# A change to a kernel

A Trainium2 kernel in raw Bass. Each change is traced through the code before it is run; then its result is given, and at the end why.

## The inputs

The reference program's inputs, by name, type and shape:

~~~text
x: float32 [6250, 128]
src: int32 [100000]
dst: int32 [100000]
edge_attr_16: float32 [100000, 16]
L0_gnn_Wq: float32 [128, 128]
L0_gnn_Wk: float32 [128, 128]
L0_gnn_Wv: float32 [128, 128]
L0_gnn_W0: float32 [128, 128]
L0_gnn_ln1_g: float32 [128]
L0_gnn_ln1_b: float32 [128]
L0_gnn_fc1_w: float32 [128, 512]
L0_gnn_fc1_b: float32 [512]
L0_gnn_fc2_w: float32 [512, 128]
L0_gnn_fc2_b: float32 [128]
L0_gnn_ln2_g: float32 [128]
L0_gnn_ln2_b: float32 [128]
L1_gnn_req_emb: float32 [1, 16]
L1_gnn_W1f: float32 [160, 128]
L1_gnn_b1f: float32 [128]
L1_gnn_W2f: float32 [128, 128]
L1_gnn_b2f: float32 [128]
L1_gnn_W1b: float32 [160, 128]
L1_gnn_b1b: float32 [128]
L1_gnn_W2b: float32 [128, 128]
L1_gnn_b2b: float32 [128]
L1_gnn_Wu: float32 [128, 128]
L1_gnn_bu: float32 [128]
L1_gnn_eps: float32 [1]
~~~

## The kernel

This version passes the check below. Parts that the changes do not touch are left out, as marked.

~~~python
from contextlib import ExitStack
import concourse.bass as bass
from concourse import mybir
F32 = mybir.dt.float32
BF16 = mybir.dt.bfloat16
I32 = mybir.dt.int32
ALU = mybir.AluOpType
ACT = mybir.ActivationFunctionType
AX_X = mybir.AxisListType.X
ds = bass.ds
P = 128
N = 6250
D = 128
E = 100000
H = 8
DH = D // H
FF = 512
FC = FF // P
EA = 16
HALF = E // 2
EPS = 1e-5
BIG = 1e30
NT = 125
TILES = N // NT
GRP = 5
GROUPS = TILES // GRP
assert TILES * NT == N and GROUPS * GRP == TILES
G = 4
CH = G * P
VT = 2 * TILES
BASE1 = -(-(HALF + CH) // CH) * CH
END1 = BASE1 + HALF
CP = 32
AW = DH + 1
RW = H * AW
LW = D + 1
U = 6
LAG = 4
TR, TC = 88, 3
TE = TR * TC
ITERS = -(-((E + (CH - 1) * (TILES + 1)) // CH + LAG) // U)
assert ITERS * U + LAG <= TE
MAGIC = 1.5 * 2 ** 23
BASE = 8
EP, EQ = 125, 400
def gnn_kernel(nc, x, src, dst, ea, wq, wk, wv, w0, ln1g, ln1b, fc1w, fc1b, fc2w, fc2b, ln2g, ln2b,
               req, w1f, b1f, w2f, b2f, w1b, b1b, w2b, b2b, wu, bu, eps, out):
    with ExitStack() as ctx:
        def dram(name, shape, dt):
            return nc.dram_tensor(name, shape, dt, kind="Internal").ap()
        def sb(name, shape, dt=F32):
            return ctx.enter_context(nc.sbuf_tensor(name, shape, dt))
        def sem(name):
            return ctx.enter_context(nc.semaphore(name))
# ... lines 55 to 66 left out
        xs = sb("xs", [P, TILES * D])
        ident = sb("ident", [P, P])
# ... lines 69 to 74 left out
        w0_sb = sb("w0_sb", [P, D])
        fc1_sb = sb("fc1_sb", [P, FF])
        fc2_sb = sb("fc2_sb", [P, FC, D])
        fc1b_sb = sb("fc1b_sb", [P, FC])
        rows = sb("rows", [P, 5, D])
        w1x = sb("w1x", [P, 2 * D])
# ... lines 81 to 91 left out
        eps_ln = sb("eps_ln", [P, 1])
# ... lines 93 to 99 left out
        ARENA = 38000
        arena = sb("arena", [P, ARENA])
        top = [0]
        def carve(n, start=None):
            if start is not None:
                top[0] = start
            a = arena[:, top[0]:top[0] + n]
            top[0] += n
            assert top[0] <= ARENA, top[0]
            return a
        PENW = CH + 8
        acc0 = carve((TILES + 1) * RW, 0)
# ... lines 112 to 157 left out
        spos = carve(VT)
        hotv = carve(VT)
        col = carve(8 * TC)
        tbe = carve(16 * 2 + 12)
        av = carve(GRP * D, (TILES + 1) * RW)
        rden = carve(GRP * H)
        nT = carve(GRP * P)
        res = carve(GRP * D)
        h1 = carve(GRP * D)
        h1c = carve(GRP * D)
        ffT = carve(FC * GRP * P)
        stats = carve(GRP * 6)
        mv = carve(GRP * 2)
        sd = carve(GRP)
        rs = carve(GRP)
        yst = carve(GRP * 2 * D)
        acc1 = carve((VT + 1) * LW, 0)
        late = max(top[0], (TILES + 1) * RW + 17000)
        con1 = carve(3 * G * LW, late)
        eaT = carve(2 * P)
        deg3 = carve(GRP * 3)
# ... lines 179 to 182 left out
        dcol1 = carve(U * G)
        idx1 = carve(U * G).bitcast(I32)
        late_end = top[0]
        aT = carve(GRP * P * 3, late_end - (U * G * D + U * CH + 2 * CH + U * P + 2 * U * G))
        degT = carve(GRP * P)
        fin = carve(GRP * D)
        fstats = carve(GRP * 6)
        fmv = carve(GRP * 2)
        fsd = carve(GRP)
        frs = carve(GRP)
        fout = carve(GRP * D)
        fx = carve(3 * GRP * D)
        ps = ctx.enter_context(nc.psum_tensor("ps", [P, 8 * 512], F32))
        def bank(b, n=1):
            return ps[:, b * 512:(b + n) * 512]
        s_zero = sem("s_zero"); s_const = sem("s_const"); s_pool = sem("s_pool")
# ... lines 199 to 207 left out
        l_ix = [sem(f"l_ix{k}") for k in range(U)]
        l_g = [sem(f"l_g{k}") for k in range(U)]
        l_hot = sem("l_hot"); l_kq = sem("l_kq"); l_kt = sem("l_kt"); l_kc = sem("l_kc"); l_prod = sem("l_prod"); l_s = sem("l_s")
        l_scr = sem("l_scr"); l_f = sem("l_f"); l_c = sem("l_c"); l_d = sem("l_d"); l_e = sem("l_e")
        l_pv = sem("l_pv"); l_agg = sem("l_agg"); l_acc = sem("l_acc"); l_over = sem("l_over"); l_dcr = sem("l_dcr"); l_rsc = sem("l_rsc"); l_at = sem("l_at"); m_over = sem("m_over")
        n_a = sem("n_a"); n_aTp = sem("n_aTp"); n_aT = sem("n_aT"); n_emb = sem("n_emb")
        n_var = sem("n_var"); n_sd = sem("n_sd"); n_h1 = sem("n_h1"); n_hTp = sem("n_hTp")
        n_hT = sem("n_hT"); n_f1 = sem("n_f1"); n_f1s = sem("n_f1s"); n_f2 = sem("n_f2")
        n_h1c = sem("n_h1c"); n_x1 = sem("n_x1"); n_x1c = sem("n_x1c"); n_xTp = sem("n_xTp"); n_xT = sem("n_xT")
        n_y = sem("n_y"); n_ys = sem("n_ys"); n_yo = sem("n_yo"); n_yfree = sem("n_yfree")
        m_zero = sem("m_zero"); m_pool = sem("m_pool")
        m_ld = [sem(f"m_ld{k}") for k in range(U)]
        m_ix = [sem(f"m_ix{k}") for k in range(U)]
# ... lines 221 to 224 left out
        f_var = sem("f_var"); f_sd = sem("f_sd"); f_out = sem("f_out"); f_dma = sem("f_dma"); f_free = sem("f_free")
# ... lines 226 to 228 left out
        v3 = lambda a, b: a.rearrange("p (b c) -> p b c", b=b)
        def bases(eng, *pairs):
            for s_, lag in pairs:
                eng.sem_inc(s_, BASE - lag)
        def counter(eng, name, start):
            c = eng.alloc_register(name)
            eng.reg_mov(c, start)
            return c
        def linker(eng, s_):
            made = eng.alloc_register("made")
            eng.reg_mov(made, 0)
            def link(ins, apart=False):
                ins.then_inc(s_, 1)
                eng.reg_add(made, made, 1)
                if apart:
                    eng.wait_ge(s_, 1)
                eng.wait_ge(s_, made)
            return link
        @block.sync
        def _(sp):
            for k, w in enumerate((wq, wk, wv)):
                sp.dma_start(wqkv[:, k * D:(k + 1) * D], w).then_inc(s_w, 16)
            sp.wait_ge(s_zero, 1)
            sp.dma_start(v3(xs[:, :], TILES)[0:NT], x.rearrange("(t p) d -> p t d", p=NT)).then_inc(s_x, 16)
            sp.dma_start(v3(dsti, 2)[0:EP], dst_halves).then_inc(s_dst, 16)
            sp.dma_start(v3(srci, 2)[0:EP], src_halves).then_inc(s_dst, 16)
# ... lines 255 to 353 left out
        def _(pool):
# ... lines 355 to 365 left out
            g.affine_select(out=blockones[:, :], in_=blockones[:, :], compare_op=ALU.is_ge, fill=0.0, base=DH - 1,
                            pattern=[[DH, H]], channel_multiplier=-1).then_inc(s_const, 1)
            g.iota(iota_row[:, :], [[1, P]], base=0, channel_multiplier=0, allow_small_or_imprecise_dtypes=True).then_inc(s_const, 1)
            g.iota(iota_col[:, :], [[0, 1]], base=0, channel_multiplier=1, allow_small_or_imprecise_dtypes=True).then_inc(s_const, 1)
# ... lines 370 to 380 left out
            with pool.Fori(0, GROUPS) as i:
                pool.wait_ge(s_q, i + 1)
                g.tensor_copy(xcp, xs[:, ds(i * (GRP * D), GRP * D)]).then_inc(s_xcp, 1)
            g.memset(arena[:, zero0:zero1 - U * kvw], 0.0).then_inc(s_init, 1)
            pool.wait_ge(s_cnt, 1)
# ... lines 386 to 389 left out
            pool.wait_ge(s_ea, 16 * 10)
            g.memset(acc0, 0.0).then_inc(s_init, 1)
            pool.wait_ge(s_qs, GROUPS + 1)
            pool.wait_ge(s_kvo, 16 * GROUPS)
            g.memset(kv[:, (U - 1) * kvw:], 0.0).then_inc(s_kz, 1)
            g.memset(kv[:, (U - 3) * kvw:(U - 1) * kvw], 0.0).then_inc(s_kz, 1)
# ... lines 396 to 413 left out
            pool.wait_ge(l_over, 3)
            g.memset(con1, 1.0).then_inc(m_pool, 1)
            g.memset(eaT, 1.0).then_inc(m_pool, 1)
            g.memset(deg3, 1.0).then_inc(m_pool, 1)
            g.memset(yg, 0.0).then_inc(m_pool, 1)
            g.memset(arena[:, late + 3 * G * LW + 2 * P + GRP * 3 + U * G * D:late_end], 0.0).then_inc(m_pool, 1)
            pool.sem_inc(n_x1c, 1)
            with pool.Fori(0, GROUPS) as i:
                pool.wait_ge(n_h1, i + 1)
                g.tensor_tensor(v3(h1c, GRP), v3(h1, GRP), rows[:, 2:3, :].to_broadcast([P, GRP, D]), ALU.add).then_inc(n_h1c, 1)
                pool.wait_ge(n_x1, i + 1)
                g.tensor_copy(xs[:, ds(i * (GRP * D), GRP * D)], res).then_inc(n_x1c, 1)
            pool.wait_ge(m_pool, 5)
            pool.wait_ge(n_yo, 32 * GROUPS)
            pool.reg_mov(slot_free, BASE - U + 1)
            pool.reg_mov(landed, 16)
            n1 = pool.value_load(iters_sb[0:1, 1:2], min_val=1, max_val=ITERS)
            yg_s = yg.rearrange("p (u g d) -> p u g d", u=U, g=G)
# ... lines 432 to 442 left out
            with pool.Fori(0, GROUPS) as i:
                pool.wait_ge(f_deg, i + 1)
                g.tensor_copy(fx[:, 2 * GRP * D:], xs[:, ds(i * (GRP * D), GRP * D)]).then_inc(f_x, 1)
        @block.scalar
        def _(act):
            a = nc.scalar
            row = lambda t: t.rearrange("(a n) -> a n", a=1)
            act.dma_start(w0_sb[:, :], w0).then_inc(s_w2, 16)
            act.dma_start(fc1_sb[:, :], fc1w).then_inc(s_w2, 16)
            act.dma_start(fc2_sb[:, :, :], fc2w.rearrange("(c p) d -> p c d", p=P)).then_inc(s_w2, 16)
            act.dma_start(fc1b_sb[:, :], fc1b.rearrange("(c p) -> p c", p=P), allow_slow_non_contiguous=True).then_inc(s_w2, 16)
            for k, t in enumerate((ln1g, ln1b, fc2b, ln2g, ln2b)):
                act.dma_start(rows[:, k, :], row(t).to_broadcast([P, D])).then_inc(s_w2, 16)
            for k, (w, b) in enumerate(((w1f, b1f), (w1b, b1b))):
                act.dma_start(w1x[:, k * D:(k + 1) * D], w[0:D, :]).then_inc(s_w2, 16)
                act.dma_start(w1r[:, k * D:(k + 1) * D], w[D + EA:D + 2 * EA, :]).then_inc(s_w2, 16)
                act.dma_start(b1row[:, k * D:(k + 1) * D], row(b)).then_inc(s_w2, 16)
            for k, w in enumerate((w2f, w2b, wu)):
                act.dma_start(w2wu[:, k * D:(k + 1) * D], w).then_inc(s_w2, 16)
            act.dma_start(burow[:, :], row(bu)).then_inc(s_w2, 16)
            act.dma_start(epsc[:, :], row(eps).to_broadcast([P, 1])).then_inc(s_w2, 16)
            act.wait_ge(s_blk, 3)
            for k, w in enumerate((w1f, w1b)):
# ... lines 466 to 472 left out
            with act.Fori(0, GROUPS) as i:
                act.wait_ge(s_xTp, i + 1)
                a.activation(xT, bank(2, 2)[:, 0:GRP * P], ACT.Copy).then_inc(s_xT, 1)
                act.wait_ge(s_kv, i + 1)
                act.wait_ge(s_kvfree, i + 1)
                a.activation(kvst[:, ds((i % 2) * (GRP * 2 * D), GRP * 2 * D)], bank(4, 4)[:, 0:GRP * 2 * D], ACT.Copy).then_inc(s_kvst, 1)
            act.wait_ge(s_wmm, 1)
            a.activation(w2u[:, 0:2 * D], bank(0)[:, 0:2 * D], ACT.Copy).then_inc(s_wcp, 1)
            act.wait_ge(s_wmm, 2)
            a.activation(w1blk[G * EA:G * EA + 1, :].rearrange("p (k g d) -> p k g d", k=2, g=G),
                         bank(1)[G * EA:G * EA + 1, 0:2 * D].rearrange("p (k d) -> p k d", k=2)[:, :, None, :].to_broadcast([1, 2, G, D]),
                         ACT.Copy).then_inc(s_wcp, 1)
            act.wait_ge(s_wmm, 3)
            a.activation(w2u[:, 0:2 * D], bank(2)[:, 0:2 * D], ACT.Copy).then_inc(s_wcp, 1)
            a.activation(dbu[:, :], bank(3)[0:3, 0:D], ACT.Copy).then_inc(s_wcp, 1)
            act.wait_ge(s_init, 3)
            n0 = act.value_load(iters_sb[0:1, 0:1], min_val=1, max_val=ITERS)
# ... lines 490 to 495 left out
            with act.Fori(0, n0) as i:
                for u in range(U):
                    into = act.value_load(tab_sb[0][0:1, ds(4 * (i * U + u) + 2, 1)], min_val=0, max_val=TILES * RW)
                    act.wait_ge(l_ld[u], landed_)
                    a.activation(dcr, v3(dcol, U)[:, u, :], ACT.Identity, bias=nj[0][:, ds(i * U + (u + LAG), 1)]).then_inc(l_dcr, 1)
                    act.wait_ge(l_kt, now)
                    act.wait_ge(l_prod, last_)
                    a.activation(v3(kts, 2)[:, u % 2, :], bank(2 + u % 2), ACT.Copy).then_inc(l_kc, 1)
                    act.wait_ge(l_agg, last_)
                    kp = keep[:, ds(i * U + u, 1)]
                    a.activation(rsc, bank(6 + (u - 4) % 2)[:, 0:H], ACT.Identity, scale=kp, bias=kp).then_inc(l_rsc, 1)
                    act.wait_ge(l_s, now)
                    a.activation(v3(stk, 2)[0:H, (u - 1) % 2, :], bank(4)[0:H, :], ACT.Copy).then_inc(l_scr, 1)
                    act.wait_ge(l_d, now)
                    dps = bank(5)[:, 0:40]
# ... lines 511 to 515 left out
                    a.activation(acc0[:, ds(into, RW)], v3(cur, 2)[:, u % 2, :], ACT.Copy)
                    act.reg_add(last_, last_, 1)
                    act.reg_add(now, now, 1)
                act.reg_add(landed_, landed_, 48)
            a.activation(mark[:, 2:3], eps_ln[:, :], ACT.Copy).then_inc(l_over, 1)
            act.wait_ge(l_over, 3)
            act.sem_inc(n_ys, 1)
            with act.Fori(0, GROUPS) as i:
                act.wait_ge(n_aTp, i + 1)
                a.activation(nT, bank(0, 2)[:, 0:GRP * P], ACT.Copy).then_inc(n_aT, 1)
                act.wait_ge(n_var, 3 * i + 1)
                a.activation(sd, v3(mv, GRP)[:, :, 1], ACT.Sqrt, bias=eps_ln[:, :]).then_inc(n_sd, 1)
                act.wait_ge(n_hTp, i + 1)
                a.activation(nT, bank(0, 2)[:, 0:GRP * P], ACT.Copy).then_inc(n_hT, 1)
                for c in range(FC):
                    act.wait_ge(n_f1, FC * i + (c + 1))
                    a.activation(v3(ffT, FC)[:, c, :], bank(4 + 2 * (c % 2), 2)[:, 0:GRP * P], ACT.Relu,
                                 bias=fc1b_sb[:, c:c + 1]).then_inc(n_f1s, 1)
                for k in (2, 3):
                    act.wait_ge(n_var, 3 * i + k)
                    a.activation(sd, v3(mv, GRP)[:, :, 1], ACT.Sqrt, bias=eps_ln[:, :]).then_inc(n_sd, 1)
                act.wait_ge(n_xTp, i + 1)
                a.activation(nT, bank(0, 2)[:, 0:GRP * P], ACT.Copy).then_inc(n_xT, 1)
                act.wait_ge(n_y, i + 1)
                act.wait_ge(n_yfree, i + 1)
                a.activation(yst, bank(4, 4)[:, 0:GRP * 2 * D], ACT.Copy).then_inc(n_ys, 1)
            act.wait_ge(m_pool, 5)
            bases(act, (m_eT, 0), (m_con, 1))
            n1 = act.value_load(iters_sb[0:1, 1:2], min_val=1, max_val=ITERS)
            hid_s = v3(hid, 2)
            con1_s = con1.rearrange("p (u g w) -> p u g w", u=3, g=G)
            with act.Fori(0, n1) as i:
                for u in range(U):
                    act.wait_ge(m_eTp, i * U + (u + 1 + BASE))
                    a.activation(v3(eaT, 2)[0:G * EA, u % 2, :], bank(4 * (u % 2))[0:G * EA, 0:P], ACT.Copy).then_inc(m_eT, 1)
                    act.wait_ge(m_hid, i * U + (u - 1 + 1 + BASE))
                    act.wait_ge(m_agg, i * U + (u - 4 + 1 + BASE))
                    a.activation(con1_s[:, (u - 1) % 3, :, 0:D], v3(hid_s[:, (u - 1) % 2, :], G), ACT.Relu).then_inc(m_con, 1)
            a.activation(mark[:, 3:4], eps_ln[:, :], ACT.Copy).then_inc(m_over, 1)
            act.wait_ge(m_over, 3)
            act.sem_inc(f_r, 1)
            with act.Fori(0, GROUPS) as i:
                act.wait_ge(f_deg, i + 1)
                a.activation(v3(fx[:, GRP * D:2 * GRP * D], GRP),
                             v3(acc1[:, ds(i * (GRP * LW) + TILES * LW, GRP * LW)], GRP)[:, :, 0:D], ACT.Copy).then_inc(f_b, 1)
                act.wait_ge(f_tp, i + 2)
                a.activation(aT, bank(0, 6)[:, :].rearrange("p (k n) -> p k n", k=3)[:, :, 0:GRP * P], ACT.Copy)
                a.activation(degT[0:3, :], bank(6, 2)[0:3, 0:GRP * P], ACT.Copy).then_inc(f_t, 1)
                act.wait_ge(f_o, i + 1)
                a.activation(fin, bank(0, 2)[:, 0:GRP * D], ACT.Relu).then_inc(f_r, 1)
                act.wait_ge(f_var, i + 1)
                a.activation(fsd, v3(fmv, GRP)[:, :, 1], ACT.Sqrt, bias=eps_ln[:, :]).then_inc(f_sd, 1)
        @block.tensor
        def _(pe):
            mm = nc.tensor.matmul
            tp = nc.tensor.transpose
            pe.wait_ge(s_const, 8)
            pe.wait_ge(s_bank, 1)
# ... lines 574 to 589 left out
            pe.wait_ge(s_cnt, 1)
            pe.wait_ge(s_kvst, GROUPS + 1)
            mm(bank(7)[:, 0:VT], ones[0:EP, :], cnt[0:EP, 0:VT]).then_inc(s_seg, 1)
            pe.wait_ge(s_w2, 16 * (9 + 6 + 5 + 8 + 3))
            pe.wait_ge(s_blk, 7)
            pe.wait_ge(s_qs, GROUPS + 1)
            for k in range(2):
                last = tp(bank(0)[:, k * D:(k + 1) * D], w2wu[:, k * D:(k + 1) * D], ident[:, :])
# ... lines 598 to 605 left out
            mm(bank(3)[0:3, 0:D], b2col[:, :], w2wu[:, 2 * D:3 * D], start=True, stop=False)
            mm(bank(3)[0:3, 0:D], sel3[:, :], burow[:, :], start=False, stop=True).then_inc(s_wmm, 1)
            pe.wait_ge(s_init, 3)
            pe.wait_ge(s_wcp, 4)
# ... lines 610 to 618 left out
            with pe.Fori(0, n0) as i:
                for u in range(U):
# ... lines 621 to 632 left out
                    pe.wait_ge(l_scr, last_)
                    mm(bank(4)[0:H, :], blockones[:, :], v3(prod, 2)[:, (u - 1) % 2, :]).then_inc(l_s, 1)
                    pe.wait_ge(l_c, now)
                    pe.wait_ge(l_e, last_)
# ... lines 637 to 641 left out
                    mm(dps[0:1, G * H:G * H + H], ucar[0:CP + H, w:w + 1], minus[:, :], start=True, stop=False)
                    mm(dps[0:1, G * H:G * H + H], both[:, 0, 0:1], minus_low[:, :], start=False, stop=True).then_inc(l_d, 1)
                    pe.wait_ge(l_pv, now)
                    pe.wait_ge(l_acc, last_)
# ... lines 646 to 651 left out
                    last.then_inc(l_agg, 1)
                    pe.reg_add(last_, last_, 1)
                    pe.reg_add(now, now, 1)
                pe.reg_add(landed_, landed_, 16 * G)
            mm(bank(1)[0:1, 0:1], ones[:, 0:1], ones[:, 0:1]).then_inc(l_over, 1)
            pe.wait_ge(l_over, 3)
            with pe.Fori(0, GROUPS) as i:
                pe.wait_ge(n_a, i + 1)
                for t in range(GRP):
                    last = tp(bank(0, 2)[:, t * P:(t + 1) * P], av[:, t * D:(t + 1) * D], ident[:, :])
                last.then_inc(n_aTp, 1)
                pe.wait_ge(n_aT, i + 1)
                for t in range(GRP):
                    last = mm(bank(2, 2)[:, t * D:(t + 1) * D], nT[:, t * P:(t + 1) * P], w0_sb[:, :])
                last.then_inc(n_emb, 1)
                pe.wait_ge(n_h1, i + 1)
                for t in range(GRP):
                    last = tp(bank(0, 2)[:, t * P:(t + 1) * P], h1[:, t * D:(t + 1) * D], ident[:, :])
                last.then_inc(n_hTp, 1)
                pe.wait_ge(n_hT, i + 1)
                pe.wait_ge(n_ys, i + 1)
                for c in range(FC):
                    if c >= 2:
                        pe.wait_ge(n_f1s, FC * i + (c - 1))
                    for a0, a1 in ((0, 512), (512, GRP * P)):
                        last = mm(bank(4 + 2 * (c % 2), 2)[:, a0:a1], fc1_sb[:, c * P:(c + 1) * P], nT[:, a0:a1])
                    last.then_inc(n_f1, 1)
                pe.wait_ge(n_f1s, FC * i + FC)
                for t in range(GRP):
                    for c in range(FC):
                        last = mm(bank(2, 2)[:, t * D:(t + 1) * D], v3(ffT, FC)[:, c, t * P:(t + 1) * P], fc2_sb[:, c, :],
                                  start=(c == 0), stop=(c == FC - 1))
                last.then_inc(n_f2, 1)
                pe.wait_ge(n_x1, i + 1)
                for t in range(GRP):
                    last = tp(bank(0, 2)[:, t * P:(t + 1) * P], res[:, t * D:(t + 1) * D], ident[:, :])
                last.then_inc(n_xTp, 1)
                pe.wait_ge(n_xT, i + 1)
                for t in range(GRP):
                    last = mm(bank(4, 4)[:, t * 2 * D:(t + 1) * 2 * D], nT[:, t * P:(t + 1) * P], w1x[:, :])
                last.then_inc(n_y, 1)
            pe.wait_ge(m_pool, 5)
            pe.wait_ge(n_ys, GROUPS + 1)
            bases(pe, (m_eTp, 0), (m_u, 1), (m_agg, 2))
            n1 = pe.value_load(iters_sb[0:1, 1:2], min_val=1, max_val=ITERS)
            con1_s = con1.rearrange("p (u g w) -> p u g w", u=3, g=G)
            hot1 = s1.rearrange("p (u g n) -> p u g n", u=U, g=G)
            with pe.Fori(0, n1) as i:
                for u in range(U):
# ... lines 701 to 703 left out
                    pe.wait_ge(m_eT, i * U + (u - 2 + 1 + BASE))
                    tp(bank(4 * (u % 2))[:, 0:P], v3(eat, U)[:, u, :], ident[:, :]).then_inc(m_eTp, 1)
                    pe.wait_ge(m_eT, i * U + (u - 1 + 1 + BASE))
                    pe.wait_ge(m_hid, i * U + (u - 3 + 1 + BASE))
                    mm(bank(1 + (u - 1) % 2), v3(eaT, 2)[0:G * EA + 1, (u - 1) % 2, :], w1blk[:, ds(way, CH)]).then_inc(m_u, 1)
                    pe.wait_ge(m_con, i * U + (u - 2 + 1 + BASE))
                    pe.wait_ge(m_acc, i * U + (u - 4 + 1 + BASE))
# ... lines 711 to 713 left out
                    last.then_inc(m_agg, 1)
            mm(bank(7)[0:1, 0:1], ones[:, 0:1], ones[:, 0:1]).then_inc(m_over, 1)
            pe.wait_ge(m_over, 3)
            pe.sem_inc(f_tp, 1)
# ... lines 718 to 735 left out
        def _(dve):
            v = nc.vector
            tt, ts = v.tensor_tensor, v.tensor_scalar
            link = linker(dve, s_dv)
            v.memset(xs[96:P, :], 0.0).then_inc(s_zero, 1)
            v.memset(ps[:, :], 0.0).then_inc(s_bank, 1)
            v.memset(w1blk[:, :], 0.0).then_inc(s_blk, 1)
# ... lines 743 to 851 left out
            link(ts(epsc[:, :], epsc[:, :], 1.0, None, ALU.add))
            ts(w2u[:, 2 * D:3 * D], w2wu[:, 2 * D:3 * D], epsc[:, :], None, ALU.mult).then_inc(s_wu, 1)
            dve.wait_ge(s_wu, 1)
            dve.wait_ge(s_init, 3)
# ... lines 856 to 864 left out
            F, SC = v3(fmx, 2), v3(stk, 2)
            con_s, cur_s = v3(contrib, 2), v3(cur, 2)
            with dve.Fori(0, n0) as i:
                for u in range(U):
# ... lines 869 to 872 left out
                    tt(v3(prod, 2)[:, (u - 1) % 2, :].rearrange("d (p g) -> d p g", g=G),
                       bank((u - 1) % 2).rearrange("d (p g) -> d p g", g=G),
                       v3(kts, 2)[:, (u - 1) % 2, :].rearrange("d (g p) -> d p g", g=G), ALU.mult).then_inc(l_prod, 1)
                    w = (u - 2) % 2
                    dve.wait_ge(l_scr, last_)
# ... lines 878 to 890 left out
                    tt(rows_[:, :, :, 0:DH], kv_s[:, (u - 3) % U, :, D:2 * D].rearrange("p g (h w) -> p g h w", h=H),
                       rows_[:, :, :, DH:AW].to_broadcast([P, G, H, DH]), ALU.mult).then_inc(l_pv, 1)
                    dve.wait_ge(l_rsc, last_)
                    dve.wait_ge(l_acc, last_)
                    at = atmp.rearrange("p (h w) -> p h w", h=H)
                    tt(at, cur_s[:, (u + 1) % 2, :].rearrange("p (h w) -> p h w", h=H), rsc[:, :, None].to_broadcast([P, H, AW]), ALU.mult).then_inc(l_at, 1)
                    dve.wait_ge(l_at, last_)
                    tt(cur_s[:, u % 2, :], atmp, bank(6 + (u - 4) % 2)[:, H:H + RW], ALU.add).then_inc(l_acc, 1)
                    dve.reg_add(last_, last_, 1)
                dve.reg_add(landed_, landed_, 48)
            v.memset(mark[:, 0:1], 0.0).then_inc(l_over, 1)
            dve.wait_ge(l_over, 3)
            def normalise(to, t3, var, sdev, got, std_, mv_, sd_, rs_, inc=None):
                for t in range(GRP):
                    last = v.bn_stats(std_[:, t * 6:(t + 1) * 6], t3[:, t, :])
                link(last, apart=True)
                for t in range(GRP):
                    last = v.bn_aggr(mv_[:, 2 * t:2 * t + 2], std_[:, t * 6:(t + 1) * 6])
                last.then_inc(var, 1)
                dve.wait_ge(sdev, got)
                link(v.reciprocal(rs_, sd_))
                for t in range(GRP):
                    last = ts(to[:, t, :], t3[:, t, :], mv_[:, 2 * t:2 * t + 1], rs_[:, t:t + 1], ALU.subtract, ALU.mult)
                return last
            r3, h3, hc3, a4 = v3(res, GRP), v3(h1, GRP), v3(h1c, GRP), av.rearrange("p (t h w) -> p t h w", t=GRP, h=H)
            rowb = lambda k: rows[:, k:k + 1, :].to_broadcast([P, GRP, D])
            rd = rden.rearrange("p (t h) -> p t h", t=GRP)
            with dve.Fori(0, GROUPS) as i:
                sums = acc0[:, ds(i * (GRP * RW), GRP * RW)].rearrange("p (t h w) -> p t h w", t=GRP, h=H)
                xg = v3(xs[:, ds(i * (GRP * D), GRP * D)], GRP)
                link(ts(rd, sums[:, :, :, DH], 1e-9, None, ALU.add))
                link(v.reciprocal(rd, rd))
                tt(a4, sums[:, :, :, 0:DH], rd[:, :, :, None].to_broadcast([P, GRP, H, DH]), ALU.mult).then_inc(n_a, 1)
                dve.wait_ge(n_emb, i + 1)
                dve.wait_ge(n_x1c, i + 1)
                link(tt(r3, xg, v3(bank(2, 2)[:, 0:GRP * D], GRP), ALU.add))
                link(normalise(r3, r3, n_var, n_sd, 3 * i + 1, stats, mv, sd, rs))
                link(tt(r3, r3, rowb(0), ALU.mult))
                tt(h3, r3, rowb(1), ALU.add).then_inc(n_h1, 1)
                dve.wait_ge(n_f2, i + 1)
                dve.wait_ge(n_h1c, i + 1)
                link(tt(r3, hc3, v3(bank(2, 2)[:, 0:GRP * D], GRP), ALU.add))
                link(normalise(r3, r3, n_var, n_sd, 3 * i + 2, stats, mv, sd, rs))
                link(tt(r3, r3, rowb(3), ALU.mult))
                link(tt(r3, r3, rowb(4), ALU.add))
                link(tt(r3, r3, xg, ALU.add))
                normalise(r3, r3, n_var, n_sd, 3 * i + 3, stats, mv, sd, rs).then_inc(n_x1, 1)
            dve.wait_ge(n_y, GROUPS)
            dve.wait_ge(n_x1c, GROUPS + 1)
            dve.wait_ge(n_yo, 32 * GROUPS)
            v.memset(acc1, 0.0).then_inc(m_zero, 1)
            dve.wait_ge(m_zero, 1)
            dve.wait_ge(m_pool, 5)
# ... lines 944 to 946 left out
            with dve.Fori(0, n1) as i:
                for u in range(U):
# ... lines 949 to 960 left out
                    sums = acc1[:, ds(into, LW)]
                    tt(sums, sums, bank(3 + 2 * ((u - 3) % 2))[:, 0:LW], ALU.add).then_inc(m_acc, 1)
            d33, f3, o3 = v3(deg3, GRP), v3(fin, GRP), v3(fout, GRP)
            v.memset(mark[:, 1:2], 0.0).then_inc(m_over, 1)
            dve.wait_ge(m_over, 3)
            with dve.Fori(0, GROUPS) as i:
# ... lines 967 to 969 left out
                    part = v3(acc1[:, ds(i * (GRP * LW) + k * TILES * LW, GRP * LW)], GRP)
                    v.tensor_copy(d33[:, :, k:k + 1], part[:, :, D:LW])
                v.tensor_copy(v3(fx[:, 0:GRP * D], GRP), v3(acc1[:, ds(i * (GRP * LW), GRP * LW)], GRP)[:, :, 0:D]).then_inc(f_deg, 1)
                dve.wait_ge(f_r, i + 2)
                link(tt(f3, f3, xg, ALU.add))
                dve.wait_ge(f_free, i + 1)
                normalise(o3, f3, f_var, f_sd, i + 1, fstats, fmv, fsd, frs).then_inc(f_out, 1)
_INS = ['x', 'src', 'dst', 'edge_attr_16', 'L0_gnn_Wq', 'L0_gnn_Wk', 'L0_gnn_Wv', 'L0_gnn_W0', 'L0_gnn_ln1_g',
        'L0_gnn_ln1_b', 'L0_gnn_fc1_w', 'L0_gnn_fc1_b', 'L0_gnn_fc2_w', 'L0_gnn_fc2_b', 'L0_gnn_ln2_g', 'L0_gnn_ln2_b',
        'L1_gnn_req_emb', 'L1_gnn_W1f', 'L1_gnn_b1f', 'L1_gnn_W2f', 'L1_gnn_b2f', 'L1_gnn_W1b', 'L1_gnn_b1b',
        'L1_gnn_W2b', 'L1_gnn_b2b', 'L1_gnn_Wu', 'L1_gnn_bu', 'L1_gnn_eps']
_OUTS = [((6250, 128), 'float32')]
def kernel(**inputs):
# ... lines 983 to 988 left out
    for name in _INS:
        a = _np.ascontiguousarray(inputs[name])
        arrays[f"in_{name}_dram"] = a
        args.append(nc.dram_tensor(f"in_{name}_dram", a.shape, _mybir.dt.from_np(a.dtype), kind="ExternalInput").ap())
    for i, (shape, dtype) in enumerate(_OUTS):
        dt = _mybir.dt.from_np(_np.dtype(dtype))
        args.append(nc.dram_tensor(f"out_{i}_dram", shape, dt, kind="ExternalOutput").ap())
    gnn_kernel(nc, *args)
    r = _run(nc, [arrays], core_ids=[0])
    got = tuple(r.results[0][f"out_{i}_dram"] for i in range(len(_OUTS)))
    return got[0]
~~~

## The check

Each version is built for the chip and then run in the instruction-level simulator with its race detector on. The run must end, and the outputs must be finite and agree with the reference within bounds. A version can fail by a data race, a semaphore race, a deadlock, NaN or inf, wrong values, a read of memory that it has not written, or a refusal by the build. The simulator fills memory that was never written with NaN and refuses most reads of bytes that still belong to an earlier tile.

## Change 1, to the kernel above

~~~diff
--- before.py
+++ after.py
@@ -161,15 +161,16 @@
         tbe = carve(16 * 2 + 12)
         av = carve(GRP * D, (TILES + 1) * RW)
         rden = carve(GRP * H)
-        nT = carve(GRP * P)
+        nTa = carve(GRP * P)
+        nTh = carve(GRP * P)
+        nTx = carve(GRP * P)
         res = carve(GRP * D)
+        res2 = carve(GRP * D)
         h1 = carve(GRP * D)
         h1c = carve(GRP * D)
         ffT = carve(FC * GRP * P)
-        stats = carve(GRP * 6)
-        mv = carve(GRP * 2)
-        sd = carve(GRP)
-        rs = carve(GRP)
+        norm1 = [carve(n) for n in (GRP * 6, GRP * 2, GRP, GRP)]
+        norm2 = [carve(n) for n in (GRP * 6, GRP * 2, GRP, GRP)]
         yst = carve(GRP * 2 * D)
         acc1 = carve((VT + 1) * LW, 0)
         late = max(top[0], (TILES + 1) * RW + 17000)
@@ -186,10 +187,7 @@
         aT = carve(GRP * P * 3, late_end - (U * G * D + U * CH + 2 * CH + U * P + 2 * U * G))
         degT = carve(GRP * P)
         fin = carve(GRP * D)
-        fstats = carve(GRP * 6)
-        fmv = carve(GRP * 2)
-        fsd = carve(GRP)
-        frs = carve(GRP)
+        norm3 = [carve(n) for n in (GRP * 6, GRP * 2, GRP, GRP)]
         fout = carve(GRP * D)
         fx = carve(3 * GRP * D)
         ps = ctx.enter_context(nc.psum_tensor("ps", [P, 8 * 512], F32))
@@ -211,7 +209,9 @@
         l_scr = sem("l_scr"); l_f = sem("l_f"); l_c = sem("l_c"); l_d = sem("l_d"); l_e = sem("l_e")
         l_pv = sem("l_pv"); l_agg = sem("l_agg"); l_acc = sem("l_acc"); l_over = sem("l_over"); l_dcr = sem("l_dcr"); l_rsc = sem("l_rsc"); l_at = sem("l_at"); m_over = sem("m_over")
         n_a = sem("n_a"); n_aTp = sem("n_aTp"); n_aT = sem("n_aT"); n_emb = sem("n_emb")
-        n_var = sem("n_var"); n_sd = sem("n_sd"); n_h1 = sem("n_h1"); n_hTp = sem("n_hTp")
+        n_v = [sem(f"n_v{k}") for k in range(3)]
+        n_s = [sem(f"n_s{k}") for k in range(3)]
+        n_h1 = sem("n_h1"); n_hTp = sem("n_hTp")
         n_hT = sem("n_hT"); n_f1 = sem("n_f1"); n_f1s = sem("n_f1s"); n_f2 = sem("n_f2")
         n_h1c = sem("n_h1c"); n_x1 = sem("n_x1"); n_x1c = sem("n_x1c"); n_xTp = sem("n_xTp"); n_xT = sem("n_xT")
         n_y = sem("n_y"); n_ys = sem("n_ys"); n_yo = sem("n_yo"); n_yfree = sem("n_yfree")
@@ -234,6 +234,11 @@
             c = eng.alloc_register(name)
             eng.reg_mov(c, start)
             return c
+        def passes(eng, one_pass):
+            one_pass(0, None)
+            with eng.Fori(0, GROUPS - 1) as i:
+                one_pass(i + 1, i)
+            one_pass(None, GROUPS - 1)
         def linker(eng, s_):
             made = eng.alloc_register("made")
             eng.reg_mov(made, 0)
@@ -417,12 +422,15 @@
             g.memset(deg3, 1.0).then_inc(m_pool, 1)
             g.memset(yg, 0.0).then_inc(m_pool, 1)
             g.memset(arena[:, late + 3 * G * LW + 2 * P + GRP * 3 + U * G * D:late_end], 0.0).then_inc(m_pool, 1)
+            def pool_pass(new, old):
+                if new is not None:
+                    pool.wait_ge(n_h1, new + 1)
+                    g.tensor_tensor(v3(h1c, GRP), v3(h1, GRP), rows[:, 2:3, :].to_broadcast([P, GRP, D]), ALU.add).then_inc(n_h1c, 1)
+                if old is not None:
+                    pool.wait_ge(n_x1, old + 1)
+                    g.tensor_copy(xs[:, ds(old * (GRP * D), GRP * D)], res2).then_inc(n_x1c, 1)
             pool.sem_inc(n_x1c, 1)
-            with pool.Fori(0, GROUPS) as i:
-                pool.wait_ge(n_h1, i + 1)
-                g.tensor_tensor(v3(h1c, GRP), v3(h1, GRP), rows[:, 2:3, :].to_broadcast([P, GRP, D]), ALU.add).then_inc(n_h1c, 1)
-                pool.wait_ge(n_x1, i + 1)
-                g.tensor_copy(xs[:, ds(i * (GRP * D), GRP * D)], res).then_inc(n_x1c, 1)
+            passes(pool, pool_pass)
             pool.wait_ge(m_pool, 5)
             pool.wait_ge(n_yo, 32 * GROUPS)
             pool.reg_mov(slot_free, BASE - U + 1)
@@ -519,26 +527,38 @@
                 act.reg_add(landed_, landed_, 48)
             a.activation(mark[:, 2:3], eps_ln[:, :], ACT.Copy).then_inc(l_over, 1)
             act.wait_ge(l_over, 3)
+            def sqrt(k, at, norm):
+                act.wait_ge(n_v[k], at + 1)
+                a.activation(norm[2], v3(norm[1], GRP)[:, :, 1], ACT.Sqrt, bias=eps_ln[:, :]).then_inc(n_s[k], 1)
+            def relu(new, c):
+                act.wait_ge(n_f1, new * FC + (c + 1))
+                a.activation(v3(ffT, FC)[:, c, :], bank(4 + 2 * (c % 2), 2)[:, 0:GRP * P], ACT.Relu,
+                             bias=fc1b_sb[:, c:c + 1]).then_inc(n_f1s, 1)
+            def act_pass(new, old):
+                if new is not None:
+                    act.wait_ge(n_aTp, new + 1)
+                    a.activation(nTa, bank(0, 2)[:, 0:GRP * P], ACT.Copy).then_inc(n_aT, 1)
+                if old is not None:
+                    sqrt(1, old, norm2)
+                if new is not None:
+                    sqrt(0, new, norm1)
+                    act.wait_ge(n_hTp, new + 1)
+                    a.activation(nTh, bank(0, 2)[:, 0:GRP * P], ACT.Copy).then_inc(n_hT, 1)
+                    relu(new, 0)
+                    relu(new, 1)
+                if old is not None:
+                    sqrt(2, old, norm2)
+                if new is not None:
+                    relu(new, 2)
+                    relu(new, 3)
+                if old is not None:
+                    act.wait_ge(n_xTp, old + 1)
+                    a.activation(nTx, bank(0, 2)[:, 0:GRP * P], ACT.Copy).then_inc(n_xT, 1)
+                    act.wait_ge(n_y, old + 1)
+                    act.wait_ge(n_yfree, old + 1)
+                    a.activation(yst, bank(4, 3)[:, 0:GRP * 2 * D], ACT.Copy).then_inc(n_ys, 1)
             act.sem_inc(n_ys, 1)
-            with act.Fori(0, GROUPS) as i:
-                act.wait_ge(n_aTp, i + 1)
-                a.activation(nT, bank(0, 2)[:, 0:GRP * P], ACT.Copy).then_inc(n_aT, 1)
-                act.wait_ge(n_var, 3 * i + 1)
-                a.activation(sd, v3(mv, GRP)[:, :, 1], ACT.Sqrt, bias=eps_ln[:, :]).then_inc(n_sd, 1)
-                act.wait_ge(n_hTp, i + 1)
-                a.activation(nT, bank(0, 2)[:, 0:GRP * P], ACT.Copy).then_inc(n_hT, 1)
-                for c in range(FC):
-                    act.wait_ge(n_f1, FC * i + (c + 1))
-                    a.activation(v3(ffT, FC)[:, c, :], bank(4 + 2 * (c % 2), 2)[:, 0:GRP * P], ACT.Relu,
-                                 bias=fc1b_sb[:, c:c + 1]).then_inc(n_f1s, 1)
-                for k in (2, 3):
-                    act.wait_ge(n_var, 3 * i + k)
-                    a.activation(sd, v3(mv, GRP)[:, :, 1], ACT.Sqrt, bias=eps_ln[:, :]).then_inc(n_sd, 1)
-                act.wait_ge(n_xTp, i + 1)
-                a.activation(nT, bank(0, 2)[:, 0:GRP * P], ACT.Copy).then_inc(n_xT, 1)
-                act.wait_ge(n_y, i + 1)
-                act.wait_ge(n_yfree, i + 1)
-                a.activation(yst, bank(4, 4)[:, 0:GRP * 2 * D], ACT.Copy).then_inc(n_ys, 1)
+            passes(act, act_pass)
             act.wait_ge(m_pool, 5)
             bases(act, (m_eT, 0), (m_con, 1))
             n1 = act.value_load(iters_sb[0:1, 1:2], min_val=1, max_val=ITERS)
@@ -564,7 +584,7 @@
                 act.wait_ge(f_o, i + 1)
                 a.activation(fin, bank(0, 2)[:, 0:GRP * D], ACT.Relu).then_inc(f_r, 1)
                 act.wait_ge(f_var, i + 1)
-                a.activation(fsd, v3(fmv, GRP)[:, :, 1], ACT.Sqrt, bias=eps_ln[:, :]).then_inc(f_sd, 1)
+                a.activation(norm3[2], v3(norm3[1], GRP)[:, :, 1], ACT.Sqrt, bias=eps_ln[:, :]).then_inc(f_sd, 1)
         @block.tensor
         def _(pe):
             mm = nc.tensor.matmul
@@ -655,41 +675,44 @@
                 pe.reg_add(landed_, landed_, 16 * G)
             mm(bank(1)[0:1, 0:1], ones[:, 0:1], ones[:, 0:1]).then_inc(l_over, 1)
             pe.wait_ge(l_over, 3)
-            with pe.Fori(0, GROUPS) as i:
-                pe.wait_ge(n_a, i + 1)
+            def transposes(src, done):
                 for t in range(GRP):
-                    last = tp(bank(0, 2)[:, t * P:(t + 1) * P], av[:, t * D:(t + 1) * D], ident[:, :])
-                last.then_inc(n_aTp, 1)
-                pe.wait_ge(n_aT, i + 1)
-                for t in range(GRP):
-                    last = mm(bank(2, 2)[:, t * D:(t + 1) * D], nT[:, t * P:(t + 1) * P], w0_sb[:, :])
-                last.then_inc(n_emb, 1)
-                pe.wait_ge(n_h1, i + 1)
-                for t in range(GRP):
-                    last = tp(bank(0, 2)[:, t * P:(t + 1) * P], h1[:, t * D:(t + 1) * D], ident[:, :])
-                last.then_inc(n_hTp, 1)
-                pe.wait_ge(n_hT, i + 1)
-                pe.wait_ge(n_ys, i + 1)
-                for c in range(FC):
-                    if c >= 2:
-                        pe.wait_ge(n_f1s, FC * i + (c - 1))
-                    for a0, a1 in ((0, 512), (512, GRP * P)):
-                        last = mm(bank(4 + 2 * (c % 2), 2)[:, a0:a1], fc1_sb[:, c * P:(c + 1) * P], nT[:, a0:a1])
-                    last.then_inc(n_f1, 1)
-                pe.wait_ge(n_f1s, FC * i + FC)
-                for t in range(GRP):
+                    last = tp(bank(0, 2)[:, t * P:(t + 1) * P], src[:, t * D:(t + 1) * D], ident[:, :])
+                last.then_inc(done, 1)
+            def pe_pass(new, old):
+                if new is not None:
+                    pe.wait_ge(n_a, new + 1)
+                    transposes(av, n_aTp)
+                    pe.wait_ge(n_aT, new + 1)
+                    for t in range(GRP):
+                        last = mm(bank(0, 2)[:, t * D:(t + 1) * D], nTa[:, t * P:(t + 1) * P], w0_sb[:, :])
+                    last.then_inc(n_emb, 1)
+                    pe.wait_ge(n_h1, new + 1)
+                    transposes(h1, n_hTp)
+                    pe.wait_ge(n_hT, new + 1)
+                    pe.wait_ge(n_ys, new if old is not None else 1)
                     for c in range(FC):
-                        last = mm(bank(2, 2)[:, t * D:(t + 1) * D], v3(ffT, FC)[:, c, t * P:(t + 1) * P], fc2_sb[:, c, :],
-                                  start=(c == 0), stop=(c == FC - 1))
-                last.then_inc(n_f2, 1)
-                pe.wait_ge(n_x1, i + 1)
-                for t in range(GRP):
-                    last = tp(bank(0, 2)[:, t * P:(t + 1) * P], res[:, t * D:(t + 1) * D], ident[:, :])
-                last.then_inc(n_xTp, 1)
-                pe.wait_ge(n_xT, i + 1)
-                for t in range(GRP):
-                    last = mm(bank(4, 4)[:, t * 2 * D:(t + 1) * 2 * D], nT[:, t * P:(t + 1) * P], w1x[:, :])
-                last.then_inc(n_y, 1)
+                        if c >= 2:
+                            pe.wait_ge(n_f1s, new * FC + (c - 1))
+                        for a0, a1 in ((0, 512), (512, GRP * P)):
+                            last = mm(bank(4 + 2 * (c % 2), 2)[:, a0:a1], fc1_sb[:, c * P:(c + 1) * P], nTh[:, a0:a1])
+                        last.then_inc(n_f1, 1)
+                    pe.wait_ge(n_f1s, new * FC + FC)
+                    if old is not None:
+                        pe.wait_ge(n_v[1], old + 1)
+                    for t in range(GRP):
+                        for c in range(FC):
+                            last = mm(bank(2, 2)[:, t * D:(t + 1) * D], v3(ffT, FC)[:, c, t * P:(t + 1) * P], fc2_sb[:, c, :],
+                                      start=(c == 0), stop=(c == FC - 1))
+                    last.then_inc(n_f2, 1)
+                if old is not None:
+                    pe.wait_ge(n_x1, old + 1)
+                    transposes(res2, n_xTp)
+                    pe.wait_ge(n_xT, old + 1)
+                    for t in range(GRP):
+                        last = mm(bank(4, 3)[:, t * 2 * D:(t + 1) * 2 * D], nTx[:, t * P:(t + 1) * P], w1x[:, :])
+                    last.then_inc(n_y, 1)
+            passes(pe, pe_pass)
             pe.wait_ge(m_pool, 5)
             pe.wait_ge(n_ys, GROUPS + 1)
             bases(pe, (m_eTp, 0), (m_u, 1), (m_agg, 2))
@@ -900,41 +923,52 @@
                 dve.reg_add(landed_, landed_, 48)
             v.memset(mark[:, 0:1], 0.0).then_inc(l_over, 1)
             dve.wait_ge(l_over, 3)
-            def normalise(to, t3, var, sdev, got, std_, mv_, sd_, rs_, inc=None):
+            def statistics(t3, var, norm):
                 for t in range(GRP):
-                    last = v.bn_stats(std_[:, t * 6:(t + 1) * 6], t3[:, t, :])
+                    last = v.bn_stats(norm[0][:, t * 6:(t + 1) * 6], t3[:, t, :])
                 link(last, apart=True)
                 for t in range(GRP):
-                    last = v.bn_aggr(mv_[:, 2 * t:2 * t + 2], std_[:, t * 6:(t + 1) * 6])
+                    last = v.bn_aggr(norm[1][:, 2 * t:2 * t + 2], norm[0][:, t * 6:(t + 1) * 6])
                 last.then_inc(var, 1)
-                dve.wait_ge(sdev, got)
-                link(v.reciprocal(rs_, sd_))
+            def normalise(to, t3, norm):
+                link(v.reciprocal(norm[3], norm[2]))
                 for t in range(GRP):
-                    last = ts(to[:, t, :], t3[:, t, :], mv_[:, 2 * t:2 * t + 1], rs_[:, t:t + 1], ALU.subtract, ALU.mult)
+                    last = ts(to[:, t, :], t3[:, t, :], norm[1][:, 2 * t:2 * t + 1], norm[3][:, t:t + 1], ALU.subtract, ALU.mult)
                 return last
-            r3, h3, hc3, a4 = v3(res, GRP), v3(h1, GRP), v3(h1c, GRP), av.rearrange("p (t h w) -> p t h w", t=GRP, h=H)
+            r3, q3, h3, hc3, a4 = v3(res, GRP), v3(res2, GRP), v3(h1, GRP), v3(h1c, GRP), av.rearrange("p (t h w) -> p t h w", t=GRP, h=H)
             rowb = lambda k: rows[:, k:k + 1, :].to_broadcast([P, GRP, D])
             rd = rden.rearrange("p (t h) -> p t h", t=GRP)
-            with dve.Fori(0, GROUPS) as i:
-                sums = acc0[:, ds(i * (GRP * RW), GRP * RW)].rearrange("p (t h w) -> p t h w", t=GRP, h=H)
-                xg = v3(xs[:, ds(i * (GRP * D), GRP * D)], GRP)
-                link(ts(rd, sums[:, :, :, DH], 1e-9, None, ALU.add))
-                link(v.reciprocal(rd, rd))
-                tt(a4, sums[:, :, :, 0:DH], rd[:, :, :, None].to_broadcast([P, GRP, H, DH]), ALU.mult).then_inc(n_a, 1)
-                dve.wait_ge(n_emb, i + 1)
-                dve.wait_ge(n_x1c, i + 1)
-                link(tt(r3, xg, v3(bank(2, 2)[:, 0:GRP * D], GRP), ALU.add))
-                link(normalise(r3, r3, n_var, n_sd, 3 * i + 1, stats, mv, sd, rs))
-                link(tt(r3, r3, rowb(0), ALU.mult))
-                tt(h3, r3, rowb(1), ALU.add).then_inc(n_h1, 1)
-                dve.wait_ge(n_f2, i + 1)
-                dve.wait_ge(n_h1c, i + 1)
-                link(tt(r3, hc3, v3(bank(2, 2)[:, 0:GRP * D], GRP), ALU.add))
-                link(normalise(r3, r3, n_var, n_sd, 3 * i + 2, stats, mv, sd, rs))
-                link(tt(r3, r3, rowb(3), ALU.mult))
-                link(tt(r3, r3, rowb(4), ALU.add))
-                link(tt(r3, r3, xg, ALU.add))
-                normalise(r3, r3, n_var, n_sd, 3 * i + 3, stats, mv, sd, rs).then_inc(n_x1, 1)
+            def dve_pass(new, old):
+                xg = lambda at: v3(xs[:, ds(at * (GRP * D), GRP * D)], GRP)
+                if new is not None:
+                    sums = acc0[:, ds(new * (GRP * RW), GRP * RW)].rearrange("p (t h w) -> p t h w", t=GRP, h=H)
+                    link(ts(rd, sums[:, :, :, DH], 1e-9, None, ALU.add))
+                    link(v.reciprocal(rd, rd))
+                    tt(a4, sums[:, :, :, 0:DH], rd[:, :, :, None].to_broadcast([P, GRP, H, DH]), ALU.mult).then_inc(n_a, 1)
+                if old is not None:
+                    dve.wait_ge(n_f2, old + 1)
+                    dve.wait_ge(n_h1c, old + 1)
+                    dve.wait_ge(n_x1c, old + 1)
+                    link(tt(q3, hc3, v3(bank(2, 2)[:, 0:GRP * D], GRP), ALU.add))
+                    statistics(q3, n_v[1], norm2)
+                if new is not None:
+                    dve.wait_ge(n_emb, new + 1)
+                    link(tt(r3, xg(new), v3(bank(0, 2)[:, 0:GRP * D], GRP), ALU.add))
+                    statistics(r3, n_v[0], norm1)
+                    dve.wait_ge(n_s[0], new + 1)
+                    link(normalise(r3, r3, norm1))
+                    link(tt(r3, r3, rowb(0), ALU.mult))
+                    tt(h3, r3, rowb(1), ALU.add).then_inc(n_h1, 1)
+                if old is not None:
+                    dve.wait_ge(n_s[1], old + 1)
+                    link(normalise(q3, q3, norm2))
+                    link(tt(q3, q3, rowb(3), ALU.mult))
+                    link(tt(q3, q3, rowb(4), ALU.add))
+                    link(tt(q3, q3, xg(old), ALU.add))
+                    statistics(q3, n_v[2], norm2)
+                    dve.wait_ge(n_s[2], old + 1)
+                    normalise(q3, q3, norm2).then_inc(n_x1, 1)
+            passes(dve, dve_pass)
             dve.wait_ge(n_y, GROUPS)
             dve.wait_ge(n_x1c, GROUPS + 1)
             dve.wait_ge(n_yo, 32 * GROUPS)
@@ -973,7 +1007,9 @@
                 dve.wait_ge(f_r, i + 2)
                 link(tt(f3, f3, xg, ALU.add))
                 dve.wait_ge(f_free, i + 1)
-                normalise(o3, f3, f_var, f_sd, i + 1, fstats, fmv, fsd, frs).then_inc(f_out, 1)
+                statistics(f3, f_var, norm3)
+                dve.wait_ge(f_sd, i + 1)
+                normalise(o3, f3, norm3).then_inc(f_out, 1)
 _INS = ['x', 'src', 'dst', 'edge_attr_16', 'L0_gnn_Wq', 'L0_gnn_Wk', 'L0_gnn_Wv', 'L0_gnn_W0', 'L0_gnn_ln1_g',
         'L0_gnn_ln1_b', 'L0_gnn_fc1_w', 'L0_gnn_fc1_b', 'L0_gnn_fc2_w', 'L0_gnn_fc2_b', 'L0_gnn_ln2_g', 'L0_gnn_ln2_b',
         'L1_gnn_req_emb', 'L1_gnn_W1f', 'L1_gnn_b1f', 'L1_gnn_W2f', 'L1_gnn_b2f', 'L1_gnn_W1b', 'L1_gnn_b1b',
~~~

### Trace

1. Hunks in order.
 - Arena: `nT` becomes `nTa`, `nTh`, `nTx`. `res2` is new. `stats/mv/sd/rs` become `norm1` and `norm2`.
 - Final arena: `fstats`, `fmv`, `fsd`, `frs` become `norm3`, same sizes.
 - Semaphores: `n_var`, `n_sd` are replaced by `n_v[0..2]`, `n_s[0..2]`.
 - `passes`: emits (0, None), then (i+1, i) for i = 0..8, then (None, 9).
 - Pool: h1c for `new`, and `xs` copy from `res2` for `old`.
 - Activation: three sqrt roles, relus split in two pairs, y copy from banks 4–6.
 - PE: emb moves from banks 2–3 to banks 0–1. FFN for `new` precedes `transposes(res2, ...)` for `old`. y uses `bank(4, 3)`.
 - DVE: `normalise` is split, and the second half of `old` is interleaved with the first half of `new`, through q3 = `res2`.
 - Final loop: the same computation with `norm3`.

2. Space. RW = 136, so `av` starts at 51·136 = 6936. The sizes are av 640, rden 40, nTa/nTh/nTx 1920, res and res2 1280, h1 and h1c 1280, ffT 2560, norms 100, yst 1280. They sum to 9100, so the top is 16036. `late = max(top[0], 23936)`, where `top[0]` after acc1 is 101·129 = 13029, so `late` stays 23936. The later carves do not move, and yst ends below `late`.

3. Shapes. `bank(4, 3)` has 1536 columns and 1280 are used. Each y matmul covers 256 columns and never crosses a 512 boundary. Emb uses 640 columns of banks 0–1 in blocks of 128, so it does not cross either. `norm[1]` has 10 columns, and `v3(..., GRP)[:, :, 1]` picks five variances. All of these are legal.

4. Can the engines deadlock? In pass (1, 0) DVE signals `n_a` = 2, then waits for `n_f2` ≥ 1, `n_h1c` ≥ 1 and `n_x1c` ≥ 1. PE pass (0, None) gives the first, Pool pass (0, None) the second, and `pool.sem_inc(n_x1c, 1)` the third. DVE then increments `n_v[1]` and later `n_v[0]`. Activation serves `sqrt(1, ...)` then `sqrt(0, ...)`, in that order. PE produces `n_hTp`, and Activation runs relus 0 and 1 before `sqrt(2, ...)`. DVE reaches `n_v[2]` without needing relus 2 and 3. No cycle shows. In (None, 9), `n_f2` ≥ 10 comes from PE pass (9, 8), and `n_x1c` ≥ 10 from the copy of group 8. The visible chain ends. SP's yst lines are left out.

5. Banks 0–1. The av transposes are read into nTa, and PE waits for `n_aT` before emb. DVE reads emb and signals `n_h1` later, and PE waits for it before `transposes(h1, n_hTp)`. PE waits for `n_hT` before any later write there. The res2 transposes are read into nTx, and `pe.wait_ge(n_xT, old + 1)` precedes the next pass. Closed.

6. Banks 2–3. The next FFN output must not overwrite the previous one before DVE adds it to h1c. The line `pe.wait_ge(n_v[1], old + 1)` closes this, since `n_v[1]` follows the linked add.

7. Banks 4–7. FFN in pass (j, j-1) waits for `n_ys` ≥ j. With the initial 1, that means j-1 copies, the last being of group j-2, which is the last y written. y for j-1 is written after all relus of j, through `n_f1s` ≥ 4j+4. Closed.

8. h1 and h1c. DVE writes h1 for j+1 after `n_h1c` ≥ j+1, when Pool has read h1 of j, and after `n_f2` ≥ j+1, past the PE transposes of h1. Pool writes h1c of j+1 after `n_h1` ≥ j+2, which follows DVE's linked read of h1c of j. av for j+1 is written after `n_emb` ≥ j+1 in the earlier pass. The three nT buffers are likewise guarded: nTa by `n_emb`/`n_h1`, nTh by `n_f1`, nTx by `n_y` before their next rewrites.

9. norm2 is used twice per group. The second `bn_aggr` follows `n_s[1]` and a linked normalise. `sqrt(2, ...)` follows `n_v[2]`, hence the linked reciprocal. The final normalise is not linked, but the next pass waits for `n_x1c` ≥ old+1, which Pool raises after `n_x1`. So DVE's own prior reads of norm2 and writes of res2 are ordered before reuse.

10. res2 has two other readers: the Pool copy and PE's `transposes(res2, n_xTp)`. Does DVE wait for both before writing q3 again? The new code is
 `dve.wait_ge(n_f2, old + 1)`, `dve.wait_ge(n_h1c, old + 1)`, `dve.wait_ge(n_x1c, old + 1)`, then `link(tt(q3, hc3, ...))`.
 Take DVE pass (2, 1). The values needed are `n_f2` ≥ 2, `n_h1c` ≥ 2, `n_x1c` ≥ 2. The last covers only the Pool copy of group 0.

11. Who meets `n_f2` = 2? PE pass (1, 0) runs the FFN of group 1 and does `last.then_inc(n_f2, 1)`. Only afterwards comes `pe.wait_ge(n_x1, 1)` and then `transposes(res2, n_xTp)` for group 0. So `n_f2` = 2 says nothing about those transposes. `n_h1c` = 2 comes from Pool after `n_h1` = 2, also independent of them.

12. Could an earlier wait cover it? After `n_x1` = 1, DVE pass (2, 1) does two small rden operations, the a4 product with `n_a`, and the three waits. `dve.wait_ge(n_emb, new + 1)`, which would follow PE's next av transposes and so cover the res2 reads, stands after the q3 add. The linker counts DVE instructions only. No `n_xTp`, `n_xT` or `n_y` wait stands in `dve_pass`. Before the change, the write to `res` stood after `dve.wait_ge(n_emb, i + 1)`, so the moved write lost that order.

13. Therefore DVE's write of res2 for group 1 and PE's reads of res2 for group 0 are unordered. The Trainium skill's overview calls unsynchronised concurrent access by engines a real hazard, because a matmul does not block a VectorE operation without a semaphore. The pair repeats in passes up to (None, 9). Five fp32 transposes against a short DVE prologue and a Pool copy may or may not overlap in time, but no semaphore fixes the order.

14. Other places. xs: Pool writes group `old` after `n_x1`, and DVE's `xg(new)` reads another group's columns. acc1 overlays nTx, res2 and h1c, and its memset waits for `n_y` ≥ 10, `n_x1c` ≥ 11 and `n_yo`. The final loop keeps its waits `f_free` and `f_sd`. Nothing further is open.

15. Weighing: no hang, space or shape fault shows. The missing order on res2 between PE's transposes and DVE's q3 add holds on every schedule as an absent edge, first in DVE pass (2, 1). Wrong values would need an actual overlap, so a data race is the expected first report.

Verdict before the run: it fails with a data race (chance of passing: 7 in 100).

### Result

The version failed with a data race.

~~~text
RaceCondition: Single-core race (core 0)
WRITE(arena) without proper synchronization with prior op READ(arena) which is PE instruction #4137, but this WRITE is only synchronized with PE instructions through #4136.
Prior Instruction I-2153 :  PE Matmult wait:S[n_x1]>=R[PE_tmp_2109] out=[dt.float32@ps_set:[[4096, 128], [1, 128]]] in=[dt.float32@ident_set:[[128, 128], [1, 128]], dt.float32@arena_set+10176:[[38000, 128], [1, 128]]] start_tensor_calc=True stop_tensor_calc=True is_transpose=True tile_size=(128, 128) tile_position=(0, 0) 
Current Instruction I-3176 : DVE TensorTensor wait:S[n_x1c]>=R[DVE_tmp_3153] out=[dt.float32@arena_set+10176:[[38000, 128], [1, 640]]] in=[dt.float32@arena_set+11456:[[38000, 128], [1, 640]], dt.float32@ps_set+1024:[[4096, 128], [1, 640]]] op=AluOpType.add  update:S[s_dv]++1
~~~

## Trying a fix

Steps 10 to 13 found this. Offset 10176 is `res2`: PE #4137 reads it in `transposes(res2, n_xTp)`, and I-3176 is the `q3` add, waiting on `n_x1c`. The add must first wait until the previous group's transposes end, in the last pass too.

~~~diff
--- before.py
+++ after.py
@@ -949,4 +949,5 @@
                     dve.wait_ge(n_f2, old + 1)
                     dve.wait_ge(n_h1c, old + 1)
+                    dve.wait_ge(n_xTp, old)
                     dve.wait_ge(n_x1c, old + 1)
                     link(tt(q3, hc3, v3(bank(2, 2)[:, 0:GRP * D], GRP), ALU.add))
~~~

Before group `old` enters `res2`, `n_xTp` at `old` proves that group `old - 1` has been transposed; at group 0 the wait for 0 passes at once. PE needs only the `n_x1` that DVE raised in its earlier pass, besides feed-forward work already released, so no cycle appears. Only PE raises `n_xTp`. No space changes. The remaining risks are the bare loop value as a wait count and a hidden fault in SP's left-out lines. Chance of passing: 90 in 100.

The patched version passed the check.

The run confirms that the added wait orders the `q3` add after the preceding group's `res2` transposes; the patched version was not run on a chip. It cures the fault with exactly the count needed, and in the loop's passes holds back only that add and the `norm2` statistics that follow it, since the work after them waits there for `n_emb`, which PE raises later than those transposes. The wait for 0 and the bare loop value were accepted, and the suspected fault in SP's left-out lines did not show. No other printed place needs mending.

## Why change 1 failed

The deciding rule is that a buffer may be rewritten only after a wait, or a chain of waits, that cannot be met until every reader of its old contents on another engine has finished. It comes from the race report and from the Trainium skill's overview, which says that engines run in parallel and are ordered only through semaphores. Before the change, `dve.wait_ge(n_emb, i + 1)` supplied it.

A chip could compute wrong values: if `n_f2` is the last of the three waits to be met, it releases DVE just as PE starts the transposes.

The trace in hindsight. The forecast was right. Steps 10 to 12 decided it: the three waits were given their values, and `n_f2` = 2 was placed before the `res2` transposes. Recounted, the 9100 words of carves, the top of 16036, 101·129 = 13029 and the thresholds for passes (2, 1) and (None, 9) hold. Step 13 left open whether the accesses overlap in time; the result settles only that the checker finds no order. Step 4 notes that SP's `yst` lines are left out; the patched version ended in the simulator. The trace named no second fault, and the run of the patched version showed none.

To carry over. When software pipelining moves a buffer's write ahead of a wait, list every reader of the old contents, on each engine, and check that a wait still in front of the write is raised after that reader. A consumer's earlier work in the same pass, such as `n_f2` here, does not cover its later reads.
